# A change to a kernel

A Trainium2 kernel in raw Bass. Each change is traced through the code before it is run; then its result is given, and at the end why.

## The inputs

From the reference program:

~~~python
kernel_name = 'mk_macaron_d2_jaxref_r8_2c658b'
~~~

The reference program's inputs, by name, type and shape:

~~~text
L0_attn_x: float32 [8, 512, 128]
L0_attn_ln_gamma: float32 [128]
L0_attn_ln_beta: float32 [128]
L0_attn_in_proj_w: float32 [128, 512]
L0_attn_conv_w: float32 [256, 4]
L0_attn_conv_b: float32 [256]
L0_attn_x_proj_w: float32 [256, 40]
L0_attn_dt_proj_w: float32 [8, 256]
L0_attn_dt_proj_b: float32 [256]
L0_attn_A_log: float32 [256, 16]
L0_attn_D: float32 [256]
L0_attn_out_proj_w: float32 [256, 128]
L0_attn_glu_w: float32 [128, 256]
L0_attn_glu_b: float32 [256]
L0_ffn_W_gate: float32 [128, 8]
L0_ffn_W1: float32 [8, 128, 512]
L0_ffn_b1: float32 [8, 512]
L0_ffn_W2: float32 [8, 512, 128]
L0_ffn_b2: float32 [8, 128]
L1_attn_Wqkv: float32 [384, 128]
L1_attn_bqkv: float32 [384]
L1_attn_Wout: float32 [128, 128]
L1_attn_bout: float32 [128]
L1_ffn_w1s: float32 [128, 512]
L1_ffn_w2s: float32 [128, 512]
L1_ffn_w3s: float32 [512, 128]
L1_ffn_W1: float32 [8, 128, 512]
L1_ffn_W2: float32 [8, 128, 512]
L1_ffn_W3: float32 [8, 512, 128]
L1_ffn_Wg: float32 [128, 8]
~~~

## The kernel

This version passes the check below. Parts that the changes do not touch are left out, as marked.

~~~python
from contextlib import ExitStack
import numpy as np
import concourse.bass as bass
from concourse import mybir
F32 = mybir.dt.float32
F32R = mybir.dt.float32r
ALU = mybir.AluOpType
ACT = mybir.ActivationFunctionType
AX = mybir.AxisListType
NSEQ, SEQ, D = 8, 512, 128
P = 128
NT = SEQ // P
EPS = 1e-5
E = 8
HID = 512
HC = HID // P
# ... lines 17 to 19 left out
HD = D // HEADS
HG = 4
QB = 32
PAD = WIN // 2
KW = 96
ENGINES = ("pe", "act", "dve", "pool", "sp")
HEADROOM = 1 << 14
class Sems:
    def __init__(self, nc, ctx):
        self.nc, self.ctx = nc, ctx
# ... lines 30 to 40 stand in the diff
    def add(self, engine, name, emit, after=()):
# ... lines 42 to 100 stand in the diff
    for k, s in enumerate(main.steps):
        out.append(s)
        while j < m and (j + 1) * n <= (k + 1) * m:
            out.append(side.steps[j])
            j += 1
    out += side.steps[j:]
    main.steps = out
    return main
def tokens(dram, g):
    return dram[bass.ds(g * SEQ, SEQ), :].rearrange("(k p) d -> p k d", p=P)
def group_of(i, par, ahead=0):
    if i is None:
        return par
    g = i * 2 + (par + ahead)
    if par + ahead >= 2:
        g = (i * 2 + 2) % NSEQ
    return g
def layernorm(st, n, src, dst, T, after, write_after=""):
    stats, mv, sd, rs = T["stats"], T["mv"], T["sd"], T["rs"]
    def bn(eng, i):
        for k in range(NT):
            x = eng.bn_stats(stats[:, k, :], src[:, k, :])
        return x
    def agg(eng, i):
        eng.memset(T["tick"][:], 0.0)
        for k in range(NT):
            x = eng.bn_aggr(mv[:, k, :], stats[:, k, :])
        return x
    def norm(eng, i):
        for k in range(NT):
            x = eng.tensor_scalar(dst[:, k, :], src[:, k, :], mv[:, k, 0:1], rs[:, k:k + 1], ALU.subtract, ALU.mult)
        return x
    st.add("dve", n + ".stats", bn, after)
    st.add("dve", n + ".mv", agg, n + ".stats")
    st.add("act", n + ".sd", lambda eng, i: eng.activation(sd[:], mv[:, :, 1], ACT.Sqrt, bias=T["eps"][:, 0:1]), n + ".mv")
    st.add("dve", n + ".rs", lambda eng, i: eng.reciprocal(rs[:], sd[:]), n + ".sd")
    st.add("dve", n + ".out", norm, n + ".rs " + write_after)
def ln_tiles(sb):
    return dict(stats=sb("stats", [P, NT, 6]), mv=sb("mv", [P, NT, 2]), sd=sb("sd", [P, NT]), rs=sb("rs", [P, NT]), tick=sb("tick", [P, 1]))
def transposes(out, src, ident, n=NT):
    def emit(eng, i):
        for k in range(n):
            x = eng.transpose(out[:, k * P:(k + 1) * P], src[:, k, :], ident[:])
        return x
    return emit
def split_load(st, name, dram, raw, hi, lo, free=""):
# ... lines 147 to 149 left out
def three(eng, out, ahi, alo, bhi, blo, start, stop, skip=False):
    eng.matmul(out, ahi, bhi, start=start, stop=False, skip_group_check=skip)
    eng.matmul(out, ahi, blo, start=False, stop=False, skip_group_check=skip)
    return eng.matmul(out, alo, bhi, start=False, stop=stop, skip_group_check=skip)
def ffn(nc, sems, C, bank, xin, xout, w, gated):
    NE = E + 1 if gated else E
    NU = 2 if gated else 1
    with ExitStack() as ctx:
        def sb(name, shape, dt=F32):
            return ctx.enter_context(nc.sbuf_tensor(name + w["tag"], shape, dt))
        T = ln_tiles(sb)
        T["eps"] = C["eps"]
        up_hi = [sb(f"up_hi{u}", [P, NE, HID], F32R) for u in range(NU)]
        up_lo = [sb(f"up_lo{u}", [P, NE, HID], F32R) for u in range(NU)]
# ... lines 164 to 167 left out
            b1, b1_rows = sb("b1", [P, E, HC]), sb("b1_rows", [E * HC, P])
            b2 = sb("b2", [E, D])
        xp = sb("xp", [P, NT, D])
        xn = sb("xn", [P, NT, D])
        xT_hi = [sb(f"xT_hi{p}", [P, SEQ], F32R) for p in range(2)]
        xT_lo = [sb(f"xT_lo{p}", [P, SEQ], F32R) for p in range(2)]
        lg = sb("lg", [P, NT, E])
# ... lines 175 to 180 left out
        acc = [sb(f"acc{p}", [P, NT, D]) for p in range(2)]
        NR = 2
        gel = [sb(f"gel{r}", [P, SEQ]) for r in range(NR)] if gated else None
        hf = [sb(f"hf{r}", [P, SEQ]) for r in range(NR)]
        h_hi = [sb(f"h_hi{r}", [P, SEQ], F32R) for r in range(NR)]
        h_lo = [sb(f"h_lo{r}", [P, SEQ], F32R) for r in range(NR)]
        HB = bank[0:4]
        YB = bank[4:6]
        TB, GB = bank[6], bank[7]
        st = Steps()
# ... lines 191 to 198 left out
        for e in range(NE):
            r = n % len(raws)
            raw = raws[r][:].rearrange("p (c d) -> p c d", c=HC)
# ... lines 202 to 210 left out
        def prep(st, par, ahead, q):
            n = f"p{q}"
            last = lambda name: "" if ahead == 0 else name
# ... lines 214 to 221 left out
            def gate(eng, i):
                for k in range(NT):
                    t = slice(k * P, (k + 1) * P)
                    x = three(eng, GB[:, k * E:(k + 1) * E], xT_hi[q][:, t], xT_lo[q][:, t], wg_hi[:], wg_lo[:], True, True)
                return x
# ... lines 227 to 235 left out
            if gated:
# ... lines 237 to 242 left out
                st.add("dve", n + ".mk", lambda eng, i: eng.tensor_tensor(mk[q][:, :, 1:E], sel[:, :, 1:E], sel[:, :, 0:E - 1], ALU.subtract), n + ".m0")
            else:
                st.add("dve", n + ".sel", lambda eng, i: eng.tensor_tensor(sel[:], lg[:], top[:, :, 1:2].to_broadcast([P, NT, E]), ALU.is_ge), n + ".top")
                st.add("dve", n + ".sub", lambda eng, i: eng.tensor_tensor(lg[:], lg[:], top[:, :, 0:1].to_broadcast([P, NT, E]), ALU.subtract), n + ".sel")
                st.add("act", n + ".exp", lambda eng, i: eng.activation(ex[:], lg[:], ACT.Exp), n + ".sub")
                st.add("dve", n + ".pick", lambda eng, i: eng.tensor_tensor(ex[:], ex[:], sel[:], ALU.mult), n + ".exp")
                st.add("dve", n + ".sum", lambda eng, i: eng.reduce_sum(den[:], ex[:], AX.X), n + ".pick")
                st.add("dve", n + ".rec", lambda eng, i: eng.reciprocal(den[:], den[:]), n + ".sum")
                st.add("dve", n + ".wsum", lambda eng, i: eng.tensor_tensor(ex[:], ex[:], den[:, :, None].to_broadcast([P, NT, E]), ALU.mult), n + ".rec")
                st.add("dve", n + ".mk", lambda eng, i: eng.tensor_scalar(mk[q][:], ex[:], 0.5 / E, None, ALU.mult), n + ".wsum " + wfree)
        if gated:
            for q in range(2):
                st.add("dve", f"shared{q}", lambda eng, i, q=q: eng.memset(mk[q][:, :, E:E + 1], 0.5))
        pre = Steps()
# ... lines 257 to 263 stand in the diff
            jobs = [(e, c) for e in range(NE) for c in range(HC)]
            pn = f"p{q}.mk" + ("@1" if q == 0 else "")
            px = f"p{q}.xlo" + ("@1" if q == 0 else "")
            main.dma(f"acc{q}.x", lambda eng, i, q=q: eng.dma_start(acc[q][:], tokens(xin, group_of(i, q))), f"out{q}@1")
            if not gated:
                def mT(eng, i, q=q):
                    for k in range(NT):
                        x = eng.transpose(GB[0:E, k * P:(k + 1) * P], mk[q][:, k, :], C["ident"][:])
                    return x
                main.add("pe", f"b{q}.T", mT, pn + (f" b{1 - q}.acc" + ("@1" if q == 0 else "")))
                main.add("act", f"b{q}.mT", lambda eng, i: eng.copy(mkT[:], GB[0:E, :]), f"b{q}.T b{1 - q}.mm" + ("@1" if q == 0 else ""))
                def b2mm(eng, i):
                    for k in range(NT):
                        x = eng.matmul(GB[:, k * P:(k + 1) * P], mkT[:, k * P:(k + 1) * P], b2[:], start=True, stop=True)
# ... lines 278 to 288 left out
            def up(j, q=q):
                e, c = jobs[j]
                def emit(eng, i):
                    for u in range(NU):
                        s = slice(c * P, (c + 1) * P)
                        x = three(eng, HB[(j % nb) * NU + u][:], up_hi[u][:, e, s], up_lo[u][:, e, s], xT_hi[q][:], xT_lo[q][:], True, True)
                    return x
                name = f"h{q}.last" if j == len(jobs) - 1 else f"h{q}.{j}"
                main.add("pe", name, emit, px + " " + rd(j, nb))
                r = j % NR
                hn = name
                if gated:
                    main.add("act", f"g{q}.{j}", lambda eng, i: eng.activation(gel[r][:], HB[(j % nb) * NU][:], ACT.Gelu), hn + " " + nm("f", j, NR))
                    main.add("dve", f"f{q}.{j}", lambda eng, i: eng.tensor_tensor(hf[r][:], gel[r][:], HB[(j % nb) * NU + 1][:], ALU.mult), f"g{q}.{j} " + nm("l", j, NR))
                    main.add("act", f"i{q}.{j}", lambda eng, i: eng.copy(h_hi[r][:], hf[r][:]), f"f{q}.{j} " + nm("y", j, NR))
                else:
                    b = b1[:, e, c:c + 1]
                    main.add("act", f"f{q}.{j}", lambda eng, i: eng.activation(hf[r][:], HB[j % nb][:], ACT.Relu, bias=b), hn + " " + nm("l", j, NR))
                    main.add("act", f"i{q}.{j}", lambda eng, i: eng.activation(h_hi[r][:], HB[j % nb][:], ACT.Relu, bias=b), nm("y", j, NR))
                main.add("dve", f"l{q}.{j}", lambda eng, i: eng.tensor_tensor(h_lo[r][:], hf[r][:], h_hi[r][:].bitcast(F32), ALU.subtract), f"i{q}.{j} f{q}.{j} " + nm("y", j, NR))
            def rd(j, nb):
                return nm("f" if gated else "i", j, nb)
            def down(j, q=q):
                e, c = jobs[j]
                r = j % NR
                Y = YB[e % 2]
                def emit(eng, i):
                    for k in range(NT):
                        t = slice(k * P, (k + 1) * P)
                        x = three(eng, Y[:, t], h_hi[r][:, t], h_lo[r][:, t], dn_hi[:, e, c, :], dn_lo[:, e, c, :],
                                  c == 0 and k == 0, c == HC - 1 and k == NT - 1, skip=True)
                    return x
                free = ""
                if c == 0:
                    ee = e - 2
                    if ee >= 0:
                        free = f"a{q}.{ee}"
                    else:
                        ee = NE + ee
                        if NE % 2:
                            ee = NE - 1 if e % 2 == 0 else NE - 2
                        free = (f"acc{1 - q}.last" if ee == NE - 1 else f"a{1 - q}.{ee}") + ("@1" if q == 0 else "")
                main.add("pe", f"y{q}.{j}", emit, f"l{q}.{j} i{q}.{j} " + free)
                if c == HC - 1:
                    def accum(eng, i):
                        for k in range(NT):
                            x = eng.scalar_tensor_tensor(acc[q][:, k, :], Y[:, k * P:(k + 1) * P], mk[q][:, k, e:e + 1], acc[q][:, k, :], ALU.mult, ALU.add)
                        return x
                    prev = (f"acc{q}.x" + ("" if gated else f" b{q}.acc")) if e == 0 else f"a{q}.{e - 1}"
                    main.add("dve", f"acc{q}.last" if e == NE - 1 else f"a{q}.{e}", accum, f"y{q}.{j} {pn} " + prev)
            LEAD = 2
            for j in range(len(jobs) + LEAD):
                if j < len(jobs):
                    up(j)
                if j >= LEAD:
                    down(j - LEAD)
            main.dma(f"out{q}", lambda eng, i, q=q: eng.dma_start(tokens(xout, group_of(i, q)), acc[q][:]), f"acc{q}.last")
            prep(side, q, 1, 1 - q)
            cut = len(main.steps) * 3 // 4
            head, tail = Steps(), main.steps[cut:]
# ... lines 349 to 355 stand in the diff
    st.add("pool", "c.id0", lambda eng, i: eng.memset(C["ident"][:], 0.0))
    st.add("pool", "c.id", lambda eng, i: eng.affine_select(out=C["ident"][:], in_=C["ident"][:], compare_op=ALU.not_equal, fill=1.0,
                                                          base=0, pattern=[[-1, P]], channel_multiplier=1), "c.id0")
    st.add("pool", "c.one", lambda eng, i: eng.memset(C["one"][:], 1.0))
    st.add("pool", "c.eps", lambda eng, i: eng.memset(C["eps"][:], EPS))
    def powers(eng, i):
        for e in range(E):
# ... lines 363 to 369 stand in the diff
                gate=a["L0_ffn_W_gate"], b1=a["L0_ffn_b1"].rearrange("e (c p) -> (e c) p", p=P), b2=a["L0_ffn_b2"])
def ffn1_weights(a):
    def pick(shared, routed):
        return lambda e: a[routed][e] if e < E else a[shared]
    return dict(tag="_f1", up=[pick("L1_ffn_w1s", "L1_ffn_W1"), pick("L1_ffn_w2s", "L1_ffn_W2")],
                down=lambda e: pick("L1_ffn_w3s", "L1_ffn_W3")(e).rearrange("(c p) d -> p c d", p=P), gate=a["L1_ffn_Wg"])
def mamba(nc, sems, C, bank, xin, xout, a):
    with ExitStack() as ctx:
        def sb(name, shape, dt=F32):
            return ctx.enter_context(nc.sbuf_tensor(name + "_m", shape, dt))
        def two(name, shape, dt=F32):
            return [sb(name + str(p), shape, dt) for p in range(2)]
        T = ln_tiles(sb)
# ... lines 383 to 392 left out
        rows = sb("rows", [64, P])
# ... lines 394 to 400 left out
        xp = sb("xp", [P, NT, D])
        xn = sb("xn", [P, NT, D])
        xm = sb("xm", [P, NT, D])
        skip = two("skip", [P, NT, D])
        hT = sb("hT", [P, SEQ])
# ... lines 406 to 424 left out
        SB, SC, SY, SX = bank[0:2], bank[2:4], bank[4:6], bank[6:8]
        GAM, BET, CB, DV, DB, = 0, 1, 2, 4, 6
        st = Steps()
        row = lambda ap: ap.rearrange("(h p) -> h p", p=P)
# ... lines 429 to 438 left out
        for k, (w, at, o0) in enumerate([(w_b, 0, RANK), (w_b, 32, RANK), (w_c, 0, RANK + NST), (w_c, 32, RANK + NST)]):
# ... lines 440 to 459 left out
                    x = eng.tensor_scalar(diag[:, h, k, :], C["ident"][:], conv_w[:, h, k:k + 1], None, ALU.mult)
            return x
        st.add("dve", "diag", taps, "mw7")
        def prep(st, par, ahead, q):
            n = f"p{q}"
            last = lambda name: "" if ahead == 0 else name
# ... lines 466 to 476 left out
            for c in range(2 * NH):
                nm = f"{n}.in{c}"
                X = SX[(c + 1) % 2]
                before = f"{n}.h" if c < 2 else f"{n}.e{c - 2}"
# ... lines 481 to 488 left out
            for h in range(NH):
                X = SX[(h + 1) % 2]
# ... lines 491 to 497 left out
            def proj(X, w, m):
                def emit(eng, i):
                    for h in range(NH):
                        x = eng.matmul(X[0:m, :], w[:, h, :], u[q][:, h, :], start=h == 0, stop=h == NH - 1)
                    return x
# ... lines 503 to 505 left out
            for k, (w, dst) in enumerate(((w_b, bp), (w_c, cp))):
                X = SX[(k + 1) % 2]
# ... lines 508 to 511 left out
            for h in range(NH):
                X = SX[(h + 1) % 2]
                bias = cols[:, DB + h:DB + h + 1]
                st.add("pe", f"{n}.dt{h}", lambda eng, i, h=h, X=X: eng.matmul(X[:], w_dt2[:, h * P:(h + 1) * P], dtr[:], start=True, stop=True),
                       f"{n}.dtr.s {n}.spl0 {n}.spl1")
                vold = f" {n}.sp{h - 1}" if h else last(f" {prev}.sp1{back}")
                st.add("act", f"{n}.v{h}", lambda eng, i, X=X, bias=bias: eng.activation(v[:], X[:], ACT.Identity, bias=bias), f"{n}.dt{h}" + vold)
                st.add("act", f"{n}.a{h}", lambda eng, i: eng.activation(ab[:], v[:], ACT.Abs), f"{n}.v{h}")
                st.add("act", f"{n}.x{h}", lambda eng, i: eng.activation(ab[:], ab[:], ACT.Exp, scale=-1.0), f"{n}.a{h}")
                st.add("act", f"{n}.l{h}", lambda eng, i: eng.activation(ab[:], ab[:], ACT.Ln, bias=C["one"][:, 0:1]), f"{n}.x{h}")
                st.add("dve", f"{n}.sp{h}", lambda eng, i, h=h: eng.scalar_tensor_tensor(dt[q][:, h, :], v[:], 0.0, ab[:], ALU.max, ALU.add), f"{n}.l{h} " + free)
                st.add("dve", f"{n}.du{h}", lambda eng, i, h=h: eng.tensor_tensor(du[q][:, h, :], dt[q][:, h, :], u[q][:, h, :], ALU.mult), f"{n}.sp{h}")
        T["actick"] = sb("actick", [P, 1])
        pre = Steps()
        prep(pre, 0, 0, 0)
# ... lines 527 to 533 stand in the diff
            ready = f"p{q}.du1 p{q}.spl1 p{q}.spl0" if q else "p0.du1@1 p0.spl1@1 p0.spl0@1"
            jobs = [(n, h) for n in range(NST) for h in range(NH)]
            NJ = len(jobs)
            def nm(kind, j, dj, total):
                k = j - dj
                return f"{kind}{q}.{k}" if k >= 0 else f"{kind}{1 - q}.{k + total}" + ("@1" if q == 0 else "")
            def bcast(n, q=q):
                def emit(eng, i):
                    eng.matmul(SB[n % 2][:], sel[:, n, :], bp[q][:], start=True, stop=True)
                    return eng.matmul(SC[n % 2][:], sel[:, n, :], cp[q][:], start=True, stop=True)
                main.add("pe", f"bc{q}.{n}", emit, ready + " " + nm("ph", 2 * n + 1, 4, NJ))
# ... lines 545 to 586 left out
            for k2 in range(2):
                G = SC[k2][:].rearrange("p (k c) -> p k c", k=2)
                main.add("act", f"sg{q}.{k2}", (lambda G, k2: lambda eng, i: eng.activation(sg[:, 2 * k2:2 * k2 + 2, :], G[:, :, D:2 * D], ACT.Sigmoid))(G, k2),
                         f"gl{q} go{1 - q}.1{other}")
                main.add("dve", f"go{q}.{k2}", (lambda G, k2, q: lambda eng, i: eng.tensor_tensor(o[q][:, 2 * k2:2 * k2 + 2, :], G[:, :, 0:D], sg[:, 2 * k2:2 * k2 + 2, :], ALU.mult))(G, k2, q),
                         f"sg{q}.{k2} st{q}@1")
            main.add("dve", f"fin{q}", (lambda q: lambda eng, i: eng.tensor_tensor(o[q][:], o[q][:], skip[q][:], ALU.add))(q), f"go{q}.0 go{q}.1")
            main.dma(f"st{q}", (lambda q: lambda eng, i: eng.dma_start(tokens(xout, group_of(i, q)), o[q][:]))(q), f"fin{q}")
            prep(side, q, 1, 1 - q)
            cut = len(main.steps) * 3 // 4
            head = Steps()
            head.steps = main.steps[4:cut]
# ... lines 599 to 605 stand in the diff
    BB = 4
    HB = NB // 2
    VW = HG * HD + 1
    with ExitStack() as ctx:
        def sb(name, shape, dt=F32):
            return ctx.enter_context(nc.sbuf_tensor(name + "_a", shape, dt))
        T = ln_tiles(sb)
        T["eps"] = C["eps"]
        w_q, w_k = sb("w_q", [P, HG, P]), sb("w_k", [P, HG, P])
        w_v, w_o = sb("w_v", [P, D]), sb("w_o", [P, D])
        b_rows, b_cols = sb("b_rows", [2 * HG, P]), sb("b_cols", [P, 2 * HG])
        b_v, b_o = sb("b_v", [1, D]), sb("b_o", [1, D])
        ones, valid = sb("ones", [1, P]), sb("valid", [1, KP])
        band = sb("band", [P, KW])
        own = sb("own", [P, HG * HD])
        fold = sb("fold", [P, QB])
        xp, xn = sb("xp", [P, NT, D]), sb("xn", [P, NT, D])
        xT = sb("xT", [P, KP])
        two = lambda name, shape: [sb(name + str(p), shape) for p in range(2)]
# ... lines 625 to 628 left out
        mx = two("mx", [P, NB])
# ... lines 630 to 634 left out
        BS, BT, BO, BZ, BX = bank[0:2], bank[2:4], bank[4], bank[5], bank[6:8]
        st = Steps()
# ... lines 637 to 657 left out
        def quadrants(name, emit, after):
            for r in range(HG):
                last = r == HG - 1
                st.add("pool", name if last else f"{name}.{r}", lambda eng, i, r=r: emit(eng, r, slice(32 * r, 32 * r + 32)), after if r == 0 else f"{name}.{r - 1}")
        quadrants("m3", lambda eng, r, p: eng.affine_select(out=band[p, :], in_=band[p, :], compare_op=ALU.is_ge, fill=-1e30, base=0,
                                                          pattern=[[1, KW]], channel_multiplier=-1), "m2")
        quadrants("m4", lambda eng, r, p: eng.affine_select(out=band[p, :], in_=band[p, :], compare_op=ALU.is_ge, fill=-1e30, base=WIN - 1,
                                                          pattern=[[-1, KW]], channel_multiplier=1), "m3")
        quadrants("m5", lambda eng, r, p: eng.memset(own[p, HD * r:HD * r + HD], 1.0), "m4")
        quadrants("m6", lambda eng, r, p: eng.affine_select(out=fold[p, :], in_=fold[p, :], compare_op=ALU.not_equal, fill=1.0, base=0,
                                                          pattern=[[-1, QB]], channel_multiplier=1), "m5")
# ... lines 669 to 684 left out
        def prep(st, par, ahead, q):
            n = f"p{q}"
            last = lambda name: "" if ahead == 0 else name
# ... lines 688 to 697 left out
            for k, (w, g) in enumerate(units):
                X = BX[k % 2]
                W = (w_q, w_k)[w]
# ... lines 701 to 714 left out
            for k in range(NB // 4):
                X = BX[k % 2]
                def vals(eng, i, X=X, k=k):
                    for j in range(4):
                        b = 4 * k + j
                        keys = slice(b * QB, b * QB + KW)
                        eng.matmul(X[0:KW, j * D:(j + 1) * D], xT[:, keys], w_v[:], start=True, stop=False)
                        x = eng.matmul(X[0:KW, j * D:(j + 1) * D], valid[:, keys], b_v[:], start=False, stop=True)
                    return x
                st.add("pe", f"{n}.vm{k}", vals, readers[k % 2])
                st.add("act", f"{n}.v{k}", lambda eng, i, X=X, k=k: eng.copy(vb[q][:, 4 * k:4 * k + 4, :, 0:VW - 1], X[0:KW, :].rearrange("p (b g c) -> p b g c", b=4, g=HG)),
                       f"{n}.vm{k} " + vfree)
                readers[k % 2] = f"{n}.v{k}"
        pre = Steps()
# ... lines 729 to 735 stand in the diff
            main, side = Steps(), Steps()
            w1 = "" if q else "@1"
            ready = f"p{q}.e6{w1} p{q}.e7{w1}"
            main.dma(f"ox{q}", (lambda q: lambda eng, i: eng.dma_start(o[q][:], tokens(xin, group_of(i, q))))(q), f"st{q}@1")
            def before(g, kind):
                return f"{kind.format(q=q, g=g - 1)}" if g else f"{kind.format(q=1 - q, g=HG - 1)}{w1}"
            def before2(g, kind):
                return kind.format(q=q, g=g - 2) if g >= 2 else kind.format(q=1 - q, g=HG + g - 2) + w1
            def scores(g, q=q):
                S, M = s[g % 2], mx[g % 2]
                for c in range(NB // BB):
                    X = BS[c % 2]
                    def mm(eng, i, X=X, c=c):
# ... lines 749 to 761 left out
            def outputs(g, q=q):
                S = s[g % 2]
                for c in range(NB // BB):
                    k = g * (NB // BB) + c
                    X, W = BT[c % 2], pT[k % 3]
# ... lines 767 to 773 left out
                    old = f"pv{q}.{kk // 4}.{kk % 4}" if kk >= 0 else f"pv{1 - q}.{(kk + 16) // 4}.{(kk + 16) % 4}{w1}"
                    main.add("act", f"pe{q}.{g}.{c}", lambda eng, i, X=X, W=W: eng.copy(W[:].rearrange("p b q -> p (b q)"), X[0:KW, :]), f"pt{q}.{g}.{c} {old}")
                    h = c // 2
                    def pv(eng, i, W=W, c=c):
                        for j in range(BB):
                            b = c * BB + j
                            at = (b % HB) * VW
# ... lines 781 to 804 left out
            main.add("act", f"oc{q}", lambda eng, i: eng.copy(oT[:], BZ[:]), f"ot{q}.{HG - 1}.1 op{1 - q}{w1}")
            def proj(eng, i):
                for k in range(NT):
                    t = slice(k * P, (k + 1) * P)
                    eng.matmul(BT[0][:, t], oT[:, t], w_o[:], start=True, stop=False)
                    x = eng.matmul(BT[0][:, t], ones[:], b_o[:], start=False, stop=True)
                return x
            main.add("pe", f"op{q}", proj, f"oc{q} pe{q}.{HG - 1}.2")
            main.add("dve", f"op{q}.r", (lambda q: lambda eng, i: eng.tensor_tensor(o[q][:], o[q][:], BT[0][:].rearrange("p (k d) -> p k d", d=D), ALU.add))(q), f"op{q} ox{q}")
# ... lines 814 to 820 stand in the diff
         "L1_attn_Wqkv", "L1_attn_bqkv", "L1_attn_Wout", "L1_attn_bout", "L1_ffn_w1s", "L1_ffn_w2s", "L1_ffn_w3s",
         "L1_ffn_W1", "L1_ffn_W2", "L1_ffn_W3", "L1_ffn_Wg"]
TRANSPOSED = ("L1_attn_Wqkv", "L1_attn_Wout")
def program(nc, a, out):
    with ExitStack() as ctx:
        sems = Sems(nc, ctx)
# ... lines 827 to 839 stand in the diff
    nc = bacc.Bacc("TRN2", target_bir_lowering=False, num_devices=1)
    arrays, a = {}, {}
    for name in NAMES:
        v = np.asarray(inputs[name])
        if name == "L0_attn_x":
            v = v.reshape(NSEQ * SEQ, D)
        if name in TRANSPOSED:
            v = v.T
        v = np.ascontiguousarray(v)
        arrays["in_" + name] = v
        a[name] = nc.dram_tensor("in_" + name, v.shape, mybir.dt.from_np(v.dtype), kind="ExternalInput").ap()
    out = nc.dram_tensor("out_0", [NSEQ * SEQ, D], F32, kind="ExternalOutput").ap()
# ... lines 852 to 854 left out
~~~

## The check

Each version is built for the chip and then run in the instruction-level simulator with its race detector on. The run must end, and the outputs must be finite and agree with the reference within bounds. A version can fail by a data race, a semaphore race, a deadlock, NaN or inf, wrong values, a read of memory that it has not written, or a refusal by the build. The simulator fills memory that was never written with NaN and refuses most reads of bytes that still belong to an earlier tile.

## Change 1, to the kernel above

~~~diff
--- before.py
+++ after.py
@@ -30,11 +30,9 @@
         self.sem = {e: ctx.enter_context(nc.semaphore("done_" + e)) for e in ENGINES}
         self.at = {e: HEADROOM for e in ENGINES}
         self.started = False
-    def dma(self, name):
-        if name not in self.sem:
-            self.sem[name] = self.ctx.enter_context(self.nc.semaphore("dma_" + name))
-            self.at[name] = HEADROOM
-        return self.sem[name]
+    def dma(self, name, start):
+        self.sem[name] = self.ctx.enter_context(self.nc.semaphore("dma_" + name))
+        self.at[name] = start
 class Steps:
     def __init__(self):
         self.steps = []
@@ -42,59 +40,77 @@
         self.steps.append((engine, name, emit, after.split() if isinstance(after, str) else list(after), False))
     def dma(self, name, emit, after="", engine="sp"):
         self.steps.append((engine, name, emit, after.split(), True))
-    def run(self, nc, sems, count=None):
-        place, per, new = {}, {e: 0 for e in ENGINES}, []
-        for engine, name, _, _, is_dma in self.steps:
+def run(nc, sems, before=None, loop=None, count=0, after=None):
+    parts = [(p, n) for p, n in ((before, 1), (loop, count), (after, 1)) if p is not None]
+    place, new, at = {}, [], dict(sems.at)
+    per_part = []
+    for part, n in parts:
+        per, base = {}, {}
+        looped = part is loop
+        for engine, name, _, _, is_dma in part.steps:
             assert name not in place, name
             if is_dma:
                 if name not in sems.sem:
-                    sems.dma(name)
-                    new.append(name)
-                place[name], per[name] = (name, 16), 16
+                    sems.dma(name, 0 if engine == "pool" else HEADROOM)
+                    at[name] = sems.at[name]
+                    if engine != "pool":
+                        new.append(name)
+                s, k = name, 16
+                per[s] = 16
             else:
-                per[engine] += 1
-                place[name] = (engine, per[engine])
-        new_engines, sems.started = not sems.started, True
-        base = dict(sems.at)
-        def emit_all(engine, eng, i):
-            waited = {}
-            for who, name, emit, after, is_dma in self.steps:
-                if who != engine:
+                s = engine
+                k = per[s] = per.get(s, 0) + 1
+            base.setdefault(s, at[s])
+            place[name] = (s, k, looped, base)
+        for s in per:
+            at[s] += per[s] * n
+        per_part.append(per)
+    new_engines, sems.started = not sems.started, True
+    def emit_all(part, n, per, engine, eng, i):
+        waited = {}
+        for who, name, emit, after_, is_dma in part.steps:
+            if who != engine:
+                continue
+            for a in after_:
+                what, _, lag = a.partition("@")
+                s, k, looped, base = place[what]
+                inside = looped and part is loop
+                if inside:
+                    rel = k - int(lag or 0) * per[s]
+                else:
+                    rel = k + (per_part[parts.index((loop, count))][s] * (count - 1) if looped else 0)
+                key, value = (s, inside), base[s] + rel
+                if waited.get(key, -HEADROOM) >= value:
                     continue
-                for a in after:
-                    what, _, lag = a.partition("@")
-                    s, k = place[what]
-                    rel = k - int(lag or 0) * per[s]
-                    if waited.get(s, -HEADROOM) >= rel:
-                        continue
-                    waited[s] = rel
-                    eng.wait_ge(sems.sem[s], base[s] + rel if i is None else i * per[s] + (base[s] + rel))
-                emit(eng, i).then_inc(sems.sem[name if is_dma else engine], 16 if is_dma else 1)
-        def stream(engine):
-            def body(eng):
-                if new_engines:
-                    eng.sem_inc(sems.sem[engine], HEADROOM)
-                if engine == "sp":
-                    for n in new:
-                        eng.sem_inc(sems.sem[n], HEADROOM)
-                if count is None:
-                    emit_all(engine, eng, None)
-                elif any(s[0] == engine for s in self.steps):
+                waited[key] = value
+                eng.wait_ge(sems.sem[s], i * per[s] + value if inside else value)
+            emit(eng, i).then_inc(sems.sem[name if is_dma else engine], 16 if is_dma else 1)
+    def stream(engine):
+        def body(eng):
+            if new_engines:
+                eng.sem_inc(sems.sem[engine], HEADROOM)
+            if engine == "sp":
+                for n in new:
+                    eng.sem_inc(sems.sem[n], HEADROOM)
+            for (part, n), per in zip(parts, per_part):
+                if part is not loop:
+                    emit_all(part, n, per, engine, eng, None)
+                elif any(s[0] == engine for s in part.steps):
                     with eng.Fori(0, count) as i:
-                        emit_all(engine, eng, i)
-                if engine == "sp":
-                    for s in self.steps:
+                        emit_all(part, n, per, engine, eng, i)
+            if engine == "sp":
+                for part, _ in parts:
+                    for s in part.steps:
                         if s[4]:
-                            eng.wait_ge(sems.sem[s[1]], base[s[1]] + 16 * (count or 1))
-            return body
-        with nc.Block() as block:
-            block.sync(stream("sp"))
-            block.gpsimd(stream("pool"))
-            block.scalar(stream("act"))
-            block.vector(stream("dve"))
-            block.tensor(stream("pe"))
-        for s, n in per.items():
-            sems.at[s] = base[s] + n * (count or 1)
+                            eng.wait_ge(sems.sem[s[1]], at[s[1]])
+        return body
+    with nc.Block() as block:
+        block.sync(stream("sp"))
+        block.gpsimd(stream("pool"))
+        block.scalar(stream("act"))
+        block.vector(stream("dve"))
+        block.tensor(stream("pe"))
+    sems.at.update(at)
 def merge(main, side):
     out, n, m = [], len(main.steps), len(side.steps)
     j = 0
@@ -257,7 +273,7 @@
         prep(pre, 0, 0, 0)
         pre.steps = [(a, b, c, d + ((["wg.lo"] + ([] if gated else ["b1"])) if b == "p0.gate" else []), f) for a, b, c, d, f in pre.steps]
         st.steps += pre.steps
-        st.run(nc, sems)
+        run(nc, sems, before=st)
         loop = Steps()
         for q in range(2):
             main, side = Steps(), Steps()
@@ -349,7 +365,7 @@
             k0 = 12
             head.steps = main.steps[k0:cut]
             loop.steps += main.steps[:k0] + merge(head, side).steps + tail
-        loop.run(nc, sems, count=NSEQ // 2)
+        run(nc, sems, loop=loop, count=NSEQ // 2)
 def consts(nc, sems, sb):
     C = dict(ident=sb("ident", [P, P]), eps=sb("eps", [P, 1]), one=sb("one", [P, 1]), pow2=sb("pow2", [P, E]))
     st = Steps()
@@ -363,7 +379,7 @@
             x = eng.memset(C["pow2"][:, e:e + 1], float(1 << (E - 1 - e)))
         return x
     st.add("pool", "c.pow2", powers)
-    st.run(nc, sems)
+    run(nc, sems, before=st)
     return C
 def ffn0_weights(a):
     return dict(tag="_f0", up=[lambda e: a["L0_ffn_W1"][e]], down=lambda e: a["L0_ffn_W2"][e].rearrange("(c p) d -> p c d", p=P),
@@ -527,7 +543,7 @@
         needs = {"p0.h": ["cols"], "p0.in0": ["mw0"], "p0.u0": ["cols"], "p0.e0": ["z3"], "p0.conv0": ["diag"], "p0.dtr": ["mw1"],
                  "p0.bc0": ["mx0", "mx1", "mx2", "mx3"], "p0.dt0": ["mw2"], "p0.T": ["cols"], "p0.v0": ["cols"]}
         st.steps += [(e, nm, f, list(af) + needs.get(nm, []), d) for e, nm, f, af, d in pre.steps]
-        st.run(nc, sems)
+        run(nc, sems, before=st)
         loop = Steps()
         for q in range(2):
             main, side = Steps(), Steps()
@@ -599,7 +615,7 @@
             loop.steps += main.steps[:4] + merge(head, side).steps + main.steps[cut:]
         fix = {"bc0.0": ["fin1@1", "gT1@1"], "bc1.0": ["fin0", "gT0"], "bc0.1": ["fin1@1"], "bc1.1": ["fin0"]}
         loop.steps = [(e, nm, f, list(af) + fix.get(nm, []), d) for e, nm, f, af, d in loop.steps]
-        loop.run(nc, sems, count=NSEQ // 2)
+        run(nc, sems, loop=loop, count=NSEQ // 2)
 def attention(nc, sems, C, bank, xin, xout, a):
     NB = SEQ // QB
     KP = SEQ + 2 * PAD
@@ -729,7 +745,7 @@
         prep(pre, 0, 0, 0)
         needs = {"p0.m0": ["mx0", "mx1", "m8"], "p0.e0": ["b_cols", "mq"], "p0.e1": ["b_cols", "m9"], "p0.vm0": ["mw0", "mw2", "v1", "m8"], "p0.v0": ["m9"]}
         st.steps += [(e, nm, f, list(af) + needs.get(nm, []), d) for e, nm, f, af, d in pre.steps]
-        st.run(nc, sems)
+        run(nc, sems, before=st)
         loop = Steps()
         scale = float(1.0 / np.sqrt(np.float32(HD)))
         for q in range(2):
@@ -814,7 +830,210 @@
             main.dma(f"st{q}", (lambda q: lambda eng, i: eng.dma_start(tokens(xout, group_of(i, q)), o[q][:]))(q), f"op{q}.r")
             prep(side, q, 1, 1 - q)
             loop.steps += merge(main, side).steps
-        loop.run(nc, sems, count=NSEQ // 2)
+        run(nc, sems, loop=loop, count=NSEQ // 2)
+RT = NSEQ * NT + E
+XS_SHARED, XS_ROUTED = 1, NSEQ * NT + 2
+XS_TILES = XS_ROUTED + RT + 1
+TILES = NSEQ * NT
+def clear_rows(nc, sems, xs):
+    with ExitStack() as ctx:
+        zero = ctx.enter_context(nc.sbuf_tensor("zero", [P, 5, D], F32))
+        st = Steps()
+        st.add("pool", "c.zero", lambda eng, i: eng.memset(zero[:], 0.0))
+        for k in range(XS_TILES // 5):
+            st.dma(f"w{k}", (lambda k: lambda eng, i: eng.dma_start(xs[k * 5 * P:(k + 1) * 5 * P, :].rearrange("(k p) d -> p k d", p=P), zero[:]))(k), "c.zero")
+        assert XS_TILES % 5 == 0
+        run(nc, sems, before=st)
+def ffn1(nc, sems, C, bank, xin, xout, w, xs, ys):
+    NU = 2
+    with ExitStack() as ctx:
+        def sb(name, shape, dt=F32):
+            return ctx.enter_context(nc.sbuf_tensor(name + w["tag"], shape, dt))
+        U32, I32 = mybir.dt.uint32, mybir.dt.int32
+        two = lambda name, shape, dt=F32: [sb(name + str(p), shape, dt) for p in range(2)]
+        T = ln_tiles(sb)
+        T["eps"] = C["eps"]
+        up_hi = [sb(f"up_hi{u}", [P, E + 1, HID], F32R) for u in range(NU)]
+        up_lo = [sb(f"up_lo{u}", [P, E + 1, HID], F32R) for u in range(NU)]
+        dn = sb("dn", [P, E + 1, HC, D])
+        wg = sb("wg", [P, E])
+        raw = [sb(f"raw{r}", [P, HID]) for r in range(3)]
+        xp, xn, xT = two("xp", [P, NT, D]), two("xn", [P, NT, D]), sb("xT", [P, SEQ])
+        xn_all = sb("xn_all", [P, TILES, D])
+        lg = sb("lg", [P, TILES, E])
+        mx, ge, wt, v1 = sb("mx", [P, TILES]), sb("ge", [P, TILES, E]), sb("wt", [P, TILES, E]), sb("v1", [P, TILES])
+        oh, ohr = sb("oh", [P, TILES, E]), sb("ohr", [P, TILES * E], F32R)
+        tri, one_r = sb("tri", [P, P], F32R), sb("one_r", [P, P], F32R)
+        tri_f, one_f = sb("tri_f", [P, P]), sb("one_f", [P, E * TILES])
+        tot, cum, exc = sb("tot", [P, E, TILES]), sb("cum", [P, E, TILES]), sb("exc", [P, E, TILES])
+        cnt, ntl, tcum, base = sb("cnt", [P, E]), sb("ntl", [P, E]), sb("tcum", [P, E]), sb("base", [P, E])
+        steps128 = sb("steps128", [P, TILES])
+        tile_no = sb("tile_no", [1, RT + 4])
+        many = sb("many", [P, E, TILES])
+        slot_f, slot = sb("slot_f", [P, TILES]), sb("slot", [P, TILES], U32)
+        te_f, te_c, te = sb("te_f", [1, RT + 4]), sb("te_c", [1, RT + 4, E - 1]), sb("te", [1, RT + 4], I32)
+        xg = two("xg", [P, D])
+        x_hi, x_lo = two("x_hi", [P, P], F32R), two("x_lo", [P, P], F32R)
+        gel, hf, hT, yb = two("gel", [P, HID]), two("hf", [P, HID]), two("hT", [P, HID]), two("yb", [P, D])
+        HB, HT, XB, YB = bank[0:4], bank[4:6], bank[6], bank[7]
+        st, loop = Steps(), Steps()
+        st.dma("wg", lambda eng, i: eng.dma_start(wg[:], w["gate"]))
+        last, n = ["", "", ""], 0
+        for u in range(NU):
+            for e in range(E + 1):
+                r = n % 3
+                hi, lo = up_hi[u][:, e, :], up_lo[u][:, e, :]
+                st.dma(f"w{n}", (lambda r, u, e: lambda eng, i: eng.dma_start(raw[r][:], w["up"][u](e)))(r, u, e), last[r], engine="pool" if False else "act_q" if False else "sp")
+                st.add("pool", f"w{n}.hi", (lambda r, hi: lambda eng, i: eng.tensor_copy(hi, raw[r][:]))(r, hi), f"w{n}")
+                st.add("pool", f"w{n}.lo", (lambda r, hi, lo: lambda eng, i: eng.tensor_tensor(lo, raw[r][:], hi.bitcast(F32), ALU.subtract))(r, hi, lo), f"w{n}.hi")
+                last[r] = f"w{n}.lo"
+                n += 1
+        weights = st
+        st = Steps()
+        st.dma("wg", lambda eng, i: eng.dma_start(wg[:], w["gate"]))
+        for q in range(2):
+            w1 = "" if q else "@1"
+            loop.dma(f"x{q}", (lambda q: lambda eng, i: eng.dma_start(xp[q][:], tokens(xin, group_of(i, q))))(q), f"ln{q}.out@1")
+            layernorm(loop, f"ln{q}", xp[q], xn[q], T, f"x{q}", f"T{q}@1 xs{q}@1 keep{q}@1")
+            loop.dma(f"xs{q}", (lambda q: lambda eng, i: eng.dma_start(tokens(xs[XS_SHARED * P:, :], group_of(i, q)), xn[q][:]))(q), f"ln{q}.out")
+            loop.add("act", f"keep{q}", (lambda q: lambda eng, i: eng.copy(xn_all[:, bass.ds((i * 2 + q) * NT, NT), :], xn[q][:]))(q), f"ln{q}.out")
+            loop.add("pe", f"T{q}", transposes(HB[q], xn[q], C["ident"]), f"ln{q}.out xc{q}@1")
+            loop.add("act", f"xc{q}", (lambda q: lambda eng, i: eng.copy(xT[:], HB[q][:]))(q), f"T{q} gt{1 - q}{w1}")
+            def gate(eng, i, q=q):
+                for k in range(NT):
+                    x = eng.matmul(HT[q][:, k * E:(k + 1) * E], xT[:, k * P:(k + 1) * P], wg[:], start=True, stop=True)
+                return x
+            loop.add("pe", f"gt{q}", gate, f"xc{q} lg{q}@1 wg")
+            loop.add("dve", f"lg{q}", (lambda q: lambda eng, i: eng.tensor_copy(lg[:, bass.ds((i * 2 + q) * NT, NT), :], HT[q][:, 0:NT * E].rearrange("p (k e) -> p k e", e=E)))(q), f"gt{q}")
+        rt = Steps()
+        every = lambda ap, n: ap[:, :, None].to_broadcast([P, TILES, n])
+        pow2 = C["pow2"][:, None, :].to_broadcast([P, TILES, E])
+        chain = [""]
+        def dve(name, emit, extra=""):
+            rt.add("dve", name, emit, f"{chain[0]} {extra}")
+            chain[0] = name
+        tt = lambda out, a, b, op: (lambda eng, i: eng.tensor_tensor(out, a, b, op))
+        dve("r.max", lambda eng, i: eng.reduce_max(mx[:], lg[:], AX.X), "lg0 lg1")
+        dve("r.ge", tt(ge[:], lg[:], every(mx, E), ALU.is_ge))
+        dve("r.wt", tt(wt[:], ge[:], pow2, ALU.mult))
+        dve("r.v1", lambda eng, i: eng.reduce_sum(v1[:], wt[:], AX.X))
+        dve("r.st", tt(wt[:], every(v1, E), pow2, ALU.is_ge))
+        dve("r.o0", lambda eng, i: eng.tensor_copy(oh[:, :, 0:1], wt[:, :, 0:1]))
+        dve("r.oh", tt(oh[:, :, 1:E], wt[:, :, 1:E], wt[:, :, 0:E - 1], ALU.subtract))
+        dve("r.ohr", lambda eng, i: eng.tensor_copy(ohr[:], oh[:].rearrange("p t e -> p (t e)")))
+        rt.add("pe", "r.rank", lambda eng, i: eng.matmul(XB[:, 0:TILES * E], tri[:], ohr[:], start=True, stop=True), "r.ohr t.tri")
+        rt.add("pe", "r.tot", lambda eng, i: eng.matmul(YB[:, 0:TILES * E], one_r[:], ohr[:], start=True, stop=True), "r.ohr t.one")
+        dve("r.t", lambda eng, i: eng.tensor_copy(tot[:], YB[:, 0:TILES * E].rearrange("p (t e) -> p e t", e=E)), "r.tot")
+        flat = lambda t: t[:].rearrange("p e t -> p (e t)")
+        dve("r.cum", lambda eng, i: eng.tensor_tensor_scan(flat(cum), one_f[:], flat(tot), 0.0, ALU.mult, ALU.add), "t.onef")
+        dve("r.exc", tt(exc[:], cum[:], tot[:], ALU.subtract))
+        dve("r.cnt", tt(cnt[:], cum[:, :, TILES - 1], exc[:, :, 0], ALU.subtract))
+        dve("r.many", tt(many[:], cnt[:, :, None].to_broadcast([P, E, TILES]), steps128[:, None, :].to_broadcast([P, E, TILES]), ALU.is_gt), "t.s128")
+        dve("r.ntl", lambda eng, i: eng.reduce_sum(ntl[:], many[:], AX.X))
+        dve("r.tc", lambda eng, i: eng.tensor_tensor_scan(tcum[:], one_f[:, 0:E], ntl[:], 0.0, ALU.mult, ALU.add))
+        dve("r.b0", tt(base[:], tcum[:], ntl[:], ALU.subtract))
+        dve("r.b1", lambda eng, i: eng.tensor_scalar(base[:], base[:], float(P), float(XS_ROUTED * P), ALU.mult, ALU.add))
+        dve("r.b2", tt(base[:], base[:], exc[:, :, 0], ALU.subtract))
+        dve("r.pos", tt(exc[:], exc[:], base[:, :, None].to_broadcast([P, E, TILES]), ALU.add))
+        dve("r.row", tt(wt[:], XB[:, 0:TILES * E].rearrange("p (t e) -> p t e", e=E), exc[:].rearrange("p e t -> p t e"), ALU.add), "r.rank")
+        dve("r.own", tt(wt[:], wt[:], oh[:], ALU.mult))
+        dve("r.sum", lambda eng, i: eng.reduce_sum(slot_f[:], wt[:], AX.X))
+        dve("r.slot", lambda eng, i: eng.tensor_copy(slot[:], slot_f[:]))
+        dve("r.te", tt(te_c[:], tile_no[:, :, None].to_broadcast([1, RT + 4, E - 1]), tcum[0:1, None, 0:E - 1].to_broadcast([1, RT + 4, E - 1]), ALU.is_ge), "t.no")
+        dve("r.tf", lambda eng, i: eng.reduce_sum(te_f[:], te_c[:], AX.X))
+        dve("r.ti", lambda eng, i: eng.tensor_copy(te[:], te_f[:]))
+        tb = Steps()
+        tb.add("pool", "t.0", lambda eng, i: eng.memset(tri_f[:], 1.0))
+        tb.add("pool", "t.1", lambda eng, i: eng.affine_select(out=tri_f[:], in_=tri_f[:], compare_op=ALU.is_gt, fill=0.0, base=0, pattern=[[1, P]], channel_multiplier=-1), "t.0")
+        tb.add("pool", "t.tri", lambda eng, i: eng.tensor_copy(tri[:], tri_f[:]), "t.1")
+        tb.add("pool", "t.onef", lambda eng, i: eng.memset(one_f[:], 1.0))
+        tb.add("pool", "t.one", lambda eng, i: eng.tensor_copy(one_r[:], one_f[:, 0:P]), "t.onef")
+        tb.add("pool", "t.s128", lambda eng, i: eng.iota(steps128[:], [[P, TILES]], base=0, channel_multiplier=0, allow_small_or_imprecise_dtypes=True), "t.one")
+        tb.add("pool", "t.no", lambda eng, i: eng.iota(tile_no[:], [[1, RT + 4]], base=0, channel_multiplier=0, allow_small_or_imprecise_dtypes=True), "t.s128")
+        tb.steps += st.steps
+        wl = Steps()
+        wl.steps = [s for s in weights.steps if s[1] != "wg"]
+        for c in range(E + 1):
+            wl.dma(f"wd{c}", (lambda c: lambda eng, i: eng.dma_start(dn[:, c, :, :], w["down"](c)))(c))
+        wl.steps += rt.steps
+        run(nc, sems, before=tb, loop=loop, count=NSEQ // 2, after=wl)
+        def tile_loop(region, tiles, expert, alongside):
+            pre, loop = Steps(), Steps()
+            row = lambda t: bass.ds(t * P, P) if not isinstance(t, int) else slice(t * P, t * P + P)
+            for t in range(2):
+                pre.dma(f"x.{t}", (lambda t: lambda eng, i: eng.dma_start(xg[t][:], xs[row(region + t), :]))(t))
+            pre.add("pe", "T.", lambda eng, i: eng.transpose(XB[:, 0:P], xg[0][:], C["ident"][:]), "x.0")
+            pre.add("act", "xh.", lambda eng, i: eng.copy(x_hi[0][:], XB[:, 0:P]), "T.")
+            pre.add("dve", "xl.", lambda eng, i: eng.tensor_tensor(x_lo[0][:], XB[:, 0:P], x_hi[0][:].bitcast(F32), ALU.subtract), "xh.")
+            pre.add("dve", "f.", lambda eng, i: eng.memset(hf[1][:], 0.0))
+            for q in range(2):
+                o = 1 - q
+                w1 = "" if q else "@1"
+                j = lambda i, d: i * 2 + (q + d)
+                def load(eng, i, q=q):
+                    return eng.dma_start(xg[q][:], xs[bass.ds(((i * 2 + (q + 2)) % tiles) * P + region * P, P), :])
+                loop.dma(f"ld{q}", load, f"T{o}{w1} T.")
+                def up(eng, i, q=q):
+                    if expert is None:
+                        r = eng.value_load(te[0:1, bass.ds(i * 2 + q, 1)], min_val=0, max_val=E - 1)
+                        W = lambda t: t[:, bass.ds(r, 1), :].rearrange("p a n -> p (a n)")
+                    else:
+                        W = lambda t: t[:, expert, :]
+                    for u in range(NU):
+                        x = three(eng, HB[2 * q + u][:], x_hi[q][:], x_lo[q][:], W(up_hi[u]), W(up_lo[u]), True, True)
+                    return x
+                loop.add("pe", f"up{q}", up, f"xl{o}{w1} xl. f{q}@1")
+                loop.add("act", f"g{q}", (lambda q: lambda eng, i: eng.activation(gel[q][:], HB[2 * q][:], ACT.Gelu))(q), f"up{q} f{q}@1")
+                loop.add("dve", f"f{q}", (lambda q: lambda eng, i: eng.tensor_tensor(hf[q][:], gel[q][:], HB[2 * q + 1][:], ALU.mult))(q), f"g{q} ht{o}{w1}")
+                def ht(eng, i, o=o):
+                    for c in range(HC):
+                        x = eng.transpose(HT[o][:, c * P:(c + 1) * P], hf[o][:, c * P:(c + 1) * P], C["ident"][:])
+                    return x
+                loop.add("pe", f"ht{q}", ht, f"f{o}{w1} f. hc{q}@1")
+                loop.add("act", f"hc{q}", (lambda o: lambda eng, i: eng.copy(hT[o][:], HT[o][:]))(o), f"ht{q} dn{q}@1")
+                loop.add("pe", f"T{q}", (lambda o: lambda eng, i: eng.transpose(XB[:, 0:P], xg[o][:], C["ident"][:]))(o), f"ld{o}{w1} x.1 xl{o}{w1}")
+                loop.add("act", f"xh{q}", (lambda o: lambda eng, i: eng.copy(x_hi[o][:], XB[:, 0:P]))(o), f"T{q} up{o}{w1}")
+                loop.add("dve", f"xl{q}", (lambda o: lambda eng, i: eng.tensor_tensor(x_lo[o][:], XB[:, 0:P], x_hi[o][:].bitcast(F32), ALU.subtract))(o), f"xh{q}")
+                def down(eng, i, q=q, o=o):
+                    if expert is None:
+                        r = eng.value_load(te_prev[0:1, bass.ds(i * 2 + q, 1)], min_val=0, max_val=E - 1)
+                        W = lambda c: dn[:, bass.ds(r, 1), c, :].rearrange("p a n -> p (a n)")
+                    else:
+                        W = lambda c: dn[:, expert, c, :]
+                    for c in range(HC):
+                        x = eng.matmul(YB[:, 0:D], hT[o][:, c * P:(c + 1) * P], W(c), start=c == 0, stop=c == HC - 1)
+                    return x
+                loop.add("pe", f"dn{q}", down, f"hc{q} yc{o}{w1}")
+                loop.add("dve", f"yc{q}", (lambda o: lambda eng, i: eng.tensor_copy(yb[o][:], YB[:, 0:D]))(o), f"dn{q} st{q}@1")
+                loop.dma(f"st{q}", (lambda q, o: lambda eng, i: eng.dma_start(ys[bass.ds(i * 2 * P + (q - 1 + region) * P, P), :], yb[o][:]))(q, o), f"yc{q}")
+            pre.steps += alongside.steps
+            run(nc, sems, before=pre, loop=loop, count=tiles // 2 + 1)
+        te_prev = sb("te_prev", [1, RT + 4], I32)
+        sc = Steps()
+        for t in range(TILES):
+            sc.dma(f"sc{t % 8}.{t}" if False else f"sc{t}", (lambda t: lambda eng, i: eng.indirect_dma_start(
+                xs[:, :], bass.IndirectOffsetOnAxis(slot[:, t:t + 1], 0), xn_all[:, t, :], None))(t), engine="pool")
+        sc.add("dve", "te.0", lambda eng, i: eng.memset(te_prev[:, 0:1], 0))
+        sc.add("dve", "te.1", lambda eng, i: eng.tensor_copy(te_prev[:, 1:RT + 4], te[:, 0:RT + 3]), "te.0")
+        tile_loop(XS_SHARED, TILES, E, sc)
+        tile_loop(XS_ROUTED, RT, None, Steps())
+        fin = Steps()
+        acc, sh = xp, xn
+        for g in range(NSEQ):
+            q = g % 2
+            for k in range(NT):
+                t = g * NT + k
+                fin.dma(f"sc{t}", (lambda t: lambda eng, i: eng.indirect_dma_start(
+                    xn_all[:, t, :], None, ys[:, :], bass.IndirectOffsetOnAxis(slot[:, t:t + 1], 0)))(t), engine="pool")
+            old = f"fo{g - 2}" if g >= 2 else ""
+            fin.dma(f"fx{g}", (lambda g, q: lambda eng, i: eng.dma_start(acc[q][:], tokens(xin, g)))(g, q), old)
+            fin.dma(f"fs{g}", (lambda g, q: lambda eng, i: eng.dma_start(sh[q][:], tokens(ys[XS_SHARED * P:, :], g)))(g, q), f"fb{g - 2}" if g >= 2 else "")
+            fin.add("dve", f"fa{g}", (lambda g, q: lambda eng, i: eng.scalar_tensor_tensor(acc[q][:], sh[q][:], 0.5, acc[q][:], ALU.mult, ALU.add))(g, q), f"fx{g} fs{g}")
+            rows = xn_all[:, g * NT:(g + 1) * NT, :]
+            fin.add("dve", f"fb{g}", (lambda rows, q: lambda eng, i: eng.scalar_tensor_tensor(acc[q][:], rows, 0.5, acc[q][:], ALU.mult, ALU.add))(rows, q),
+                    f"fa{g} " + " ".join(f"sc{g * NT + k}" for k in range(NT)))
+            fin.dma(f"fo{g}", (lambda g, q: lambda eng, i: eng.dma_start(tokens(xout, g), acc[q][:]))(g, q), f"fb{g}")
+        run(nc, sems, before=fin)
 NAMES = ["L0_attn_x", "L0_attn_ln_gamma", "L0_attn_ln_beta", "L0_attn_in_proj_w", "L0_attn_conv_w", "L0_attn_conv_b",
          "L0_attn_x_proj_w", "L0_attn_dt_proj_w", "L0_attn_dt_proj_b", "L0_attn_A_log", "L0_attn_D", "L0_attn_out_proj_w",
          "L0_attn_glu_w", "L0_attn_glu_b", "L0_ffn_W_gate", "L0_ffn_W1", "L0_ffn_b1", "L0_ffn_W2", "L0_ffn_b2",
@@ -827,13 +1046,16 @@
         C = consts(nc, sems, lambda name, shape, dt=F32: ctx.enter_context(nc.sbuf_tensor(name, shape, dt)))
         bank = [ctx.enter_context(nc.psum_tensor(f"bank{b}", [P, SEQ], F32)) for b in range(8)]
         x = [a["L0_attn_x"]] + [nc.dram_tensor(f"x{k}", [NSEQ * SEQ, D], F32, kind="Internal").ap() for k in range(1, 6)] + [out]
+        xs = nc.dram_tensor("xs", [XS_TILES * P, D], F32, kind="Internal").ap()
+        ys = nc.dram_tensor("ys", [XS_TILES * P, D], F32, kind="Internal").ap()
+        clear_rows(nc, sems, xs)
         f0, f1 = ffn0_weights(a), ffn1_weights(a)
         ffn(nc, sems, C, bank, x[0], x[1], f0, gated=False)
         mamba(nc, sems, C, bank, x[1], x[2], a)
         ffn(nc, sems, C, bank, x[2], x[3], f0 | {"tag": "_f0b"}, gated=False)
-        ffn(nc, sems, C, bank, x[3], x[4], f1, gated=True)
+        ffn1(nc, sems, C, bank, x[3], x[4], f1, xs, ys)
         attention(nc, sems, C, bank, x[4], x[5], a)
-        ffn(nc, sems, C, bank, x[5], x[6], f1 | {"tag": "_f1b"}, gated=True)
+        ffn1(nc, sems, C, bank, x[5], x[6], f1 | {"tag": "_f1b"}, xs, ys)
 def kernel(**inputs):
     import concourse.bacc as bacc
     from concourse.bass_utils import run_bass_kernel_spmd
~~~

### Trace

1. Hunks in order.
 - `Sems.dma(name, start)`: a semaphore starts at 0 (pool DMA) or HEADROOM.
 - `Steps.run` becomes `run(nc, sems, before, loop, count, after)`: bases, lags and cross-part waits are recomputed.
 - Callers in `ffn`, `consts`, `mamba` and `attention` are renamed to it.
 - `clear_rows` is new: it zeroes DRAM `xs`, 75 tiles of 128 rows.
 - `ffn1` is new: routing, DRAM `xs`/`ys`, indirect DMAs, banks 0 to 7, two tile loops and a final combine.
 - `program` allocates `xs`/`ys` and calls `ffn1` in place of the gated `ffn`.

2. Does `run` compute the right wait values? For a plain wait, `rel = k` and `base` is the `at` of the part that holds the step. `at[s] += per[s] * n` follows each part. A wait from `after` on a loop step adds `per*(count-1)`: `r.max` on `lg1` waits for the fourth trip's `lg1`, which is correct. Inside the loop the value is `i*per + base + k - lag*per`. In the first trip a lag gives at most `base`, which only earlier parts have to reach, and no `before` step waits on the loop. The key `(s, inside)` keeps constant and register waits apart. These close.

3. Semaphore starts. SP DMA names get `sem_inc(..., HEADROOM)` from SP, and `at` starts there. `sc0`..`sc31` go through pool, so they start at 0 and get no increment; the Trainium skill's DMA page asks for a DMA semaphore at 0 at first use. They reach 16 in the scatter and 32 in the gather, and the bases follow through `sems.at.update(at)`. New names: 15 in `clear_rows`, then w15 to w17, 9 `wd`, 32 `sc`, 24 `fx/fs/fo` and about ten more. That is roughly 95, below the 256 on the core, of which some are reserved, with the older names unless the omitted lines hold very many.

4. SBUF in `ffn1`, per partition: `up_hi`/`up_lo` 73728, `dn` 18432, `raw` 6144, `xp`/`xn` 8192, `xT` 2048, `xn_all` 16384, tile-loop buffers about 16 KiB, routing about 13 KiB. The sum is about 155 KB, against about 208 KiB usable. It fits.

5. First loop, trip 0. `x0` loads `xp[0]`. `ln0.out` writes `xn[0]` after `T0@1 xs0@1 keep0@1`, which are all three readers. The shared `mv/sd/rs` are safe: `ln1.mv` waits for `ln1.stats`, a count above `ln0.out`. `T0` writes bank 0 after `xc0@1`. `xc0` rewrites the single `xT` after `gt1@1`; `xc1` does so after `gt0`. `gt0` writes bank 4 after `lg0@1`, with `wg` loaded in `before`. Middle trip i=2, q=1: group 5 goes to `xn_all` tiles 20 to 23. Last trip: tiles 28 to 31 of 32. In bounds.

6. Routing values. `tri` keeps 1 where `j - p > 0`, so `r.rank` is an exclusive count within a tile. `r.v1` with `pow2[e] = 2^(7-e)` selects the first maximum, ties included. `cum` scans in (e, t) order; `exc = cum - tot`; `cnt` is each expert's total. `many` counts `cnt > 128*k` for k=0..31, which is the ceiling of `cnt/128`. `base` becomes `128*tiles_before + 4352 - exc[e,0]`, so `slot` is 4352 plus packed rows. At most 32+7=39 tiles are needed, against RT=40. `te` counts seven thresholds, giving 0..7. All integers stay below 2^24. The DVE chain waits at each step, and `r.row` waits for `r.rank`. `r.t` and `r.row` each take one PSUM input.

7. Operand legality. `tri`, `one_r`, `ohr`, `x_hi`, `x_lo`, `up_hi` and `up_lo` are F32R, each produced by a writing copy or subtract. The `rank` matmul has N=256, and `up` has N=512, one bank. Gate and down use plain F32 on both operands. Pool touches only SBUF. No fault.

8. Tile loop, q=0, i=0. `up0` uses `x_hi[0]/x_lo[0]` from `xh.`/`xl.`. `ht0` transposes `hf[1]`, zeroed by `f.`. `T0` transposes `xg[1]` after `x.1`. DVE has six steps per trip and `xl1` is the fifth, so `xl1@1` is `base-1`; with `xl.` first in `pre` that covers the read of XB. `dn0` multiplies the zeros and `st0` writes tile region-1: 0 for shared, 33 for routed. Neither holds a result.

9. Reuse in a middle trip. `ld0` fills `xg[0]` with tile 2i+2 after `T1@1`; `T1` waits for `ld0`. `xh0` writes `x_hi[1]` after `up1@1`. `f0` writes `hf[0]` after `ht1@1`, its reader. `hc0` writes `hT[1]` after `dn0@1`. `dn0` takes YB after `yc1@1`; `yc0` takes `yb[1]` after `st0@1`. Each DMA name has one transfer in flight. Queue orders: PE `up, ht, T, dn`; ACT `g, hc, xh`; DVE `f, xl, yc`. Every wait points to an earlier step in this software pipeline, so there is no cycle.

10. Last trips. Shared: count 17, t reaches 33 and the store reaches tile 33, which routed starts rewriting only in the next block. Routed: count 21, t reaches 41, store tile 40+34=74, the last of 75. `te` and `te_prev` indices reach 41 of 44. `te_prev[k]=te[k-1]` matches the one-tile delay of `down`. Loads wrap by `% tiles`; 40 is not a power of two, while the older modulus is 8. Nothing printed shows a restriction on it.

11. Unwritten memory? Padding rows of a routed tile are read from `xs`; `clear_rows` wrote all 75 tiles, and SP waits for its 15 DMAs. In the second `ffn1` the padding rows hold finite rows of the first. The gather reads `ys` only at `slot`, each row stored by the routed loop.

12. Is the scatter ordered against the shared loop? `sc{t}` writes `xs[:, :]` by `slot` while `x.0`, `x.1`, `ld0`, `ld1` read tiles 1 to 32. The 32 scatters are also unordered among themselves. Actual rows are 4352 and up (tile 34 onward) and unique; the loads end at row 4223. No bytes overlap. A detector that took the whole operand as the written range would report a race; the printed lines do not settle that. The routed loop begins in a later block, after SP waits on every `sc`.

13. Combine. `fx{g}` waits for `fo{g-2}`, `fs{g}` for `fb{g-2}`. `fb{g}` waits for its four gathers. The scale 0.5 for the shared expert matches `memset(..., 0.5)` in the old branch; the routed scale sits in omitted lines of `ffn`, so its match is not shown.

14. Weighing: no certain fault was found. The riskiest access is the indirect write to `xs` beside the shared loads; `float(XS_ROUTED * P)` in `r.b1` keeps its rows apart. Next come the modulus 40 and `value_load` driving PE operands. The forecast is a pass, with a reported DRAM race as the main alternative.

Verdict before the run: it passes the check (chance of passing: 66 in 100).

### Result

The version passed the check.

## Why change 1 passed

A near version failed with a data race:

~~~text
RaceCondition: Single-core race (core 0)
READ(mx_f1) without proper synchronization with prior op WRITE(mx_f1) which is DVE instruction #2860, but this READ is only synchronized with DVE instructions through #2859.
Prior Instruction I-9161 : DVE TensorReduce wait:S[done_dve]>=18340 out=[dt.float32@mx_f1_set:[[32, 128], [1, 32]]] in=[dt.float32@lg_f1_set:[[256, 128], [8, 32], [1, 8]]] op=AluOpType.max axis=AxisListType.X  update:S[done_dve]++1
Current Instruction I-9162 : DVE TensorTensor out=[dt.float32@ge_f1_set:[[256, 128], [1, 256]]] in=[dt.float32@lg_f1_set:[[256, 128], [1, 256]], dt.float32@mx_f1_set:[[32, 128], [1, 32], [0, 8]]] op=AluOpType.is_ge  update:S[done_dve]++1
~~~

From that version to this one:

~~~diff
--- before.py
+++ after.py
@@ -80,9 +80,8 @@
                 else:
                     rel = k + (per_part[parts.index((loop, count))][s] * (count - 1) if looped else 0)
-                key = (s, inside)
-                if waited.get(key, -HEADROOM) >= rel:
+                key, value = (s, inside), base[s] + rel
+                if waited.get(key, -HEADROOM) >= value:
                     continue
-                waited[key] = rel
-                value = base[s] + rel
+                waited[key] = value
                 eng.wait_ge(sems.sem[s], i * per[s] + value if inside else value)
             emit(eng, i).then_inc(sems.sem[name if is_dma else engine], 16 if is_dma else 1)
~~~

The change turns `run` into a scheduler over up to three parts, and the easiest place to break it is the shortcut that skips a wait already covered. In `after`, `r.max` waits on loop step `lg1`. DVE has ten steps per trip there, so `rel` is 10 + 10 × 3 = 40, counted from the loop's base. `r.ge` then waits on `r.max`, whose `rel` is only 1, counted from the later base of `after`.

The near version compared these offsets directly: 40 is at least 1, so `r.ge` lost its wait. All 26 DVE steps of `rt` have `rel` no larger than 26, so the other DVE chain waits would be dropped too; the message names only the first pair. It prints `wait:S[done_dve]>=18340` on the reduce and no wait on the `is_ge` that reads `mx_f1`. The loop's base is therefore 18300, and `r.max` completes at 18341.

This version sets `value` to `base[s] + rel` and stores that in `waited`, so 18341 exceeds 18340 and the wait is emitted. The rule comes from the code and the message. The VectorE skill page agrees: its DRAIN does not make a same-engine read after a write safe.

On a chip. No chip run of this version is shown, and a pass in the simulator leaves that open.

The trace in hindsight. The forecast was right, but its deciding step left the main risk untested. Step 2 recomputed `rel`, `base` and the key, yet not the comparison that skips a wait; step 6 then took "The DVE chain waits at each step" as given. That is true here, because `waited` holds absolute values. Step 4 is false in "routing about 13 KiB": the routing, gate and layer-norm tiles come to 14,676 bytes, about 14.3 KiB. With the other listed buffers the total is 155,988 bytes, so it still fits. The pass settles, for this checker, step 10's modulus 40 and step 12's doubt about the range of the indirect write. Step 13's match of the routed scale rested on left-out lines; the values passed.

To carry over. When a scheduler that drops covered waits is extended to several parts with different bases, check that the remembered and new thresholds are compared as absolute semaphore values, starting with an engine that waits first on an earlier part and then, at a later step, on its own.
